# A change to a kernel

A Trainium2 kernel in Tile for eight cores. Each change is traced through the code before it is run; then its result is given, and at the end why.

## The inputs

From the reference program:

~~~python
kernel_name = 'mk_adaln_d1_jaxref_r8_0be8da'
~~~

The reference program's inputs, by name, type and shape, before any split over the cores:

~~~text
L0_attn_x: bfloat16 [8, 512, 128]
L0_attn_pre_norm_w: bfloat16 [128]
L0_attn_conv_w: bfloat16 [128, 1, 4]
L0_attn_conv_b: bfloat16 [128]
L0_attn_w_a: bfloat16 [128, 128]
L0_attn_w_i: bfloat16 [128, 128]
L0_attn_w_v: bfloat16 [128, 128]
L0_attn_out_proj_w: bfloat16 [128, 128]
L0_attn_decay_bias: bfloat16 [128]
L0_attn_ffn_norm_w: bfloat16 [128]
L0_attn_w_gate_up: bfloat16 [1024, 128]
L0_attn_w_down: bfloat16 [128, 512]
L0_ffn_gamma: bfloat16 [128]
L0_ffn_beta: bfloat16 [128]
L0_ffn_Wr: bfloat16 [128, 8]
L0_ffn_br: bfloat16 [8]
L0_ffn_W1: bfloat16 [8, 128, 512]
L0_ffn_b1: bfloat16 [8, 512]
L0_ffn_W2: bfloat16 [8, 512, 128]
L0_ffn_b2: bfloat16 [8, 128]
L0_c: bfloat16 [8, 128]
L0_wmod: bfloat16 [128, 768]
~~~

## The kernel

This version passes the check below.

~~~python
from contextlib import ExitStack
from concourse import mybir
from concourse.masks import make_identity
F32 = mybir.dt.float32
BF = mybir.dt.bfloat16
ALU = mybir.AluOpType
ACT = mybir.ActivationFunctionType
AX = mybir.AxisListType
ET = mybir.EngineType
ALL = ("core_a", "core_b", "hbm")
LNEXP = "natural_log_exp_and_others"
def input_shard_spec():
    return {"L0_attn_x": (ALL, None, None), "L0_c": (ALL, None)}
def kernel(tc, ins, outs):
    nc = tc.nc
    pe, act, dve, pool, sp = nc.tensor, nc.scalar, nc.vector, nc.gpsimd, nc.sync
    out = outs[0]
    g = lambda k: ins[k][(slice(None),) * len(ins[k].shape)]
    with ExitStack() as es:
        sb = es.enter_context(tc.sbuf_pool(name="sb", bufs=1))
        ps = es.enter_context(tc.psum_pool(name="ps", bufs=1))
        def S(shape, dt, name):
            return sb.tile(shape, dt, name=name)
        def bank(tag, bufs, shape=(128, 512), dt=F32):
            return ps.tile(list(shape), dt, name=tag, tag=tag, bufs=bufs)
        W = lambda: bank("w", 4)
        TR = lambda: bank("tr", 1, (128, 512), BF)
        HV = lambda t_, h: t_[:, 256 * h:256 * h + 256]
        es.enter_context(tc.manual_schedule(engines={ET.PE, ET.Activation, ET.DVE, ET.Pool, ET.SP}))
        def load(t_, src):
            sp.dma_start(out=t_, in_=src)
        def col(k):
            t_ = S([128, 1], BF, "c_" + k)
            src = g(k)
            load(t_[:], src.rearrange("a d -> d a") if len(src.shape) == 2 else src.rearrange("(d a) -> d a", a=1))
            return t_
        x_sb = S([128, 2, 2, 128], BF, "x_sb")
        xv = g("L0_attn_x")[0].rearrange("(h p j) d -> p h j d", p=128, j=2)
        load(x_sb[:, 0], xv[:, 0])
        load(x_sb[:, 1], xv[:, 1])
        cT = col("L0_c")
        wmod = S([128, 768], BF, "wmod")
        load(wmod[:, 0:256], g("L0_wmod")[:, 0:256])
        wq = S([128, 3, 128], BF, "wq")
        for i, k in enumerate(["L0_attn_w_v", "L0_attn_w_a", "L0_attn_w_i"]):
            load(wq[:, i, :], g(k))
        load(wmod[:, 256:768], g("L0_wmod")[:, 256:768])
        cw = S([128, 4], BF, "cw")
        load(cw[:], g("L0_attn_conv_w").rearrange("d a k -> d (a k)"))
        pnw = col("L0_attn_pre_norm_w")
        cvb = col("L0_attn_conv_b")
        dcb = col("L0_attn_decay_bias")
        wo = S([128, 128], BF, "wo")
        load(wo[:], g("L0_attn_out_proj_w"))
        wgu = S([128, 2, 4, 128], BF, "wgu")
        load(wgu[:], g("L0_attn_w_gate_up").rearrange("(h p c) d -> p h c d", h=2, c=4))
        fnw = col("L0_attn_ffn_norm_w")
        wd = S([128, 128, 4], BF, "wd")
        load(wd[:], g("L0_attn_w_down").rearrange("d (p c) -> d p c", c=4))
        w1 = S([128, 8, 128, 4], BF, "w1")
        w2 = S([128, 8, 4, 128], BF, "w2")
        b1 = S([128, 8, 4], BF, "b1")
        load(w2[:, 0:4], g("L0_ffn_W2")[0:4].rearrange("e (p c) h -> p e c h", c=4))
        load(b1[:], g("L0_ffn_b1").rearrange("e (p c) -> p e c", c=4))
        load(w2[:, 4:8], g("L0_ffn_W2")[4:8].rearrange("e (p c) h -> p e c h", c=4))
        b2 = S([8, 128], BF, "b2")
        load(b2[:], g("L0_ffn_b2"))
        load(w1[:, 0:4], g("L0_ffn_W1")[0:4].rearrange("e d (p c) -> d e p c", c=4))
        gam = col("L0_ffn_gamma")
        bet = col("L0_ffn_beta")
        wr = S([128, 8], BF, "wr")
        load(wr[:], g("L0_ffn_Wr"))
        br = S([128, 8], BF, "br")
        load(br[:], g("L0_ffn_br").rearrange("(a e) -> a e", a=1).to_broadcast([128, 8]))
        load(w1[:, 4:8], g("L0_ffn_W1")[4:8].rearrange("e d (p c) -> d e p c", c=4))
        act.preload_act_table_set(LNEXP)
        om = S([128, 128], BF, "om")
        dve.memset(om[:], 1.0 / 128)
        junk = S([128, 512], BF, "junk")
        dve.memset(junk[:], 0.0)
        ident = S([128, 128], BF, "ident")
        make_identity(nc, ident[:])
        identf = S([128, 128], F32, "identf")
        pool.tensor_copy(identf[:], ident[:])
        eln = S([128, 1], F32, "eln")
        dve.memset(eln[:], 1e-5)
        erm = S([128, 1], F32, "erm")
        dve.memset(erm[:], 1e-6)
        hnT = S([128, 515], BF, "hnT")
        dve.memset(hnT[:, 0:3], 0.0)
        ones1 = S([1, 128], BF, "ones1")
        dve.memset(ones1[:], 1.0)
        onesc = S([128, 256], F32, "onesc")
        pool.memset(onesc[:], 1.0)
        rb1 = S([128, 8, 4], BF, "rb1")
        def warm(n, cols=256):
            t_ = bank("jk", 1)
            for _ in range(n):
                pe.matmul(t_[:, 0:cols], om[:], junk[:, 0:cols], start=True, stop=True)
        warm(12)
        xs = lambda h, j: x_sb[:, h, j, :]
        mv = S([128, 2, 2, 2], F32, "mv")
        st = S([128, 2, 2, 6], F32, "st")
        lnv = S([128, 2, 2], F32, "lnv")
        rs = S([128, 2, 2], F32, "rs")
        z = S([128, 2, 2, 128], F32, "z")
        ce_ = S([128, 1], F32, "ce_")
        sc_ = S([128, 1], BF, "sc_")
        mod = S([128, 6], F32, "mod")
        sa, ca, ga, sb_, cb, gb = [mod[:, i:i + 1] for i in range(6)]
        def stats(h):
            for j in range(2):
                dve.bn_stats(st[:, h, j, :], xs(h, j))
            for j in range(2):
                dve.bn_aggr(mv[:, h, j, :], st[:, h, j, :])
        def rstd(h):
            act.activation(lnv[:, h], mv[:, h, :, 1], ACT.Ln, bias=eln[:])
            act.activation(rs[:, h], lnv[:, h], ACT.Exp, scale=-0.5)
        hT = S([128, 512], F32, "hT")
        hb = S([128, 512], BF, "hb")
        sq = S([128, 512], BF, "sq")
        lnr = S([128, 512], F32, "lnr")
        R = S([128, 512], F32, "R")
        tj = lambda ap: ap.rearrange("d (p j) -> d j p", j=2)
        zps = [None, None]
        def znorm(h, j):
            dve.tensor_scalar(z[:, h, j], xs(h, j), mv[:, h, j, 0:1], rs[:, h, j:j + 1], op0=ALU.subtract, op1=ALU.mult)
        def ztr(h):
            zps[h] = W()
            for j in range(2):
                pe.transpose(zps[h][:, j * 128:(j + 1) * 128], z[:, h, j], identf[:])
        def hmod(h):
            dve.tensor_scalar(tj(HV(hT, h)), zps[h][:, 0:256].rearrange("d (j p) -> d j p", j=2), ca, sa, op0=ALU.mult, op1=ALU.add)
        def rms(h, src, dst, eps, lnt, Rt):
            mp_ = W()
            pe.matmul(mp_[:, 0:256], om[:], HV(dst, h), start=True, stop=True)
            act.activation(HV(lnt, h), mp_[:, 0:256], ACT.Ln, bias=eps[:])
            act.activation(HV(Rt, h), HV(lnt, h), ACT.Exp, scale=-0.5)
        stats(0)
        stats(1)
        act.activation(lnv[:, 0], mv[:, 0, :, 1], ACT.Ln, bias=eln[:])
        act.activation(ce_[:], cT[:], ACT.Exp, scale=-1.0)
        act.activation(rs[:, 0], lnv[:, 0], ACT.Exp, scale=-0.5)
        rstd(1)
        dve.tensor_scalar(ce_[:], ce_[:], 1.0, None, op0=ALU.add)
        znorm(0, 0)
        dve.reciprocal(ce_[:], ce_[:])
        znorm(0, 1)
        dve.tensor_tensor(sc_[:], ce_[:], cT[:], op=ALU.mult)
        znorm(1, 0)
        znorm(1, 1)
        xT = S([128, 512], BF, "xT")
        xtp = ps.tile([128, 512], BF, name="xo", tag="xo", bufs=2)
        for h in range(2):
            for j in range(2):
                pe.transpose(xtp[:, 256 * h + 128 * j:256 * h + 128 * j + 128], xs(h, j), ident[:])
        mp = W()
        mpb = bank("xo", 2)
        def modcol(i, o):
            one = i in (1, 4)
            pe.matmul(o, wmod[:, 128 * i:128 * i + 128], sc_[:], start=True, stop=not one)
            if one:
                pe.matmul(o, ones1[:], ones1[:, 0:1], start=False, stop=True)
        ztr(0)
        for i in range(2):
            modcol(i, mp[:, i:i + 1])
        dve.tensor_copy(mod[:, 0:2], mp[:, 0:2])
        wqp = TR()
        for j in range(3):
            pe.transpose(wqp[:, j * 128:(j + 1) * 128], wq[:, j, :], ident[:])
        ztr(1)
        hmod(0)
        hmod(1)
        for i in range(2, 6):
            modcol(i, mpb[:, i:i + 1])
        warm(5)
        wqT = S([128, 3, 128], BF, "wqT")
        act.copy(xT[:].rearrange("d (h p j) -> d h j p", h=2, j=2), xtp[:].rearrange("d (h j p) -> d h j p", h=2, j=2))
        act.copy(wqT[:].rearrange("p a b -> p (a b)"), wqp[:, 0:384])
        act.activation(HV(sq, 0), HV(hT, 0), ACT.Square)
        act.activation(HV(sq, 1), HV(hT, 1), ACT.Square)
        mp_ = [W(), W()]
        for h in range(2):
            pe.matmul(mp_[h][:, 0:256], om[:], HV(sq, h), start=True, stop=True)
            warm(2)
        act.activation(HV(lnr, 0), mp_[0][:, 0:256], ACT.Ln, bias=erm[:])
        act.activation(HV(lnr, 1), mp_[1][:, 0:256], ACT.Ln, bias=erm[:])
        act.activation(HV(R, 0), HV(lnr, 0), ACT.Exp, scale=-0.5)
        act.activation(HV(R, 1), HV(lnr, 1), ACT.Exp, scale=-0.5)
        act.preload_act_table_set("sigmoid_and_others")
        scw = S([128, 4], F32, "scw")
        dve.tensor_tensor(scw[:], cw[:], pnw[:].to_broadcast([128, 4]), op=ALU.mult)
        wk = S([128, 4, 3, 128], BF, "wk")
        def taps(k):
            dve.tensor_scalar(wk[:, k].rearrange("p a b -> p (a b)"), wqT[:].rearrange("p a b -> p (a b)"), scw[:, k:k + 1], None, op0=ALU.mult)
        dve.tensor_copy(mod[:, 2:6], mpb[:, 2:6])
        for k in range(4):
            taps(k)
        woT = S([128, 3, 128], BF, "woT")
        wot0 = bank("tr", 1)
        pe.matmul(wot0[:, 0:128], wo[:], ident[:], start=True, stop=True)
        dve.tensor_copy(woT[:, 0], wot0[:, 0:128])
        bias = S([128, 3], F32, "bias")
        bp = W()
        for j in range(3):
            pe.matmul(bp[:, j:j + 1], wqT[:, j, :], cvb[:], start=True, stop=True)
        warm(3)
        for h in range(2):
            dve.tensor_tensor(hnT[:, 3 + 256 * h:259 + 256 * h], HV(hT, h), HV(R, h), op=ALU.mult)
        Cm = S([128, 128], BF, "Cm")
        pool.tensor_tensor(Cm[:], ident[:], om[:], op=ALU.subtract)
        for h in range(2):
            pool.tensor_copy(HV(hb, h), HV(hT, h))
        sgn = S([128, 2], F32, "sgn")
        m2 = mod[:, 2:6:3]
        pool.tensor_scalar(sgn[:], m2, 0.0, 2.0, op0=ALU.is_ge, op1=ALU.mult)
        pool.tensor_scalar(sgn[:], sgn[:], -1.0, None, op0=ALU.add)
        pool.tensor_tensor(m2, m2, sgn[:], op=ALU.mult)
        pool.tensor_scalar(m2, m2, 0.25, None, op0=ALU.max)
        pool.tensor_tensor(m2, m2, sgn[:], op=ALU.mult)
        gbc = S([128, 2, 128], BF, "gbc")
        gs = S([128, 2], F32, "gs")
        pool.tensor_copy(gs[:, 0:1], gb)
        pool.tensor_tensor(gs[:, 1:2], gb, sb_, op=ALU.mult)
        gc = S([128, 1], F32, "gc")
        pool.tensor_tensor(gc[:], gb, cb, op=ALU.mult)
        sbc = S([128, 1], BF, "sbc")
        pool.tensor_copy(sbc[:], sb_)
        fnwf = S([128, 1], F32, "fnwf")
        pool.tensor_copy(fnwf[:], fnw[:])
        gbe = S([128, 2], F32, "gbe")
        b1f = S([128, 8, 4], F32, "b1f")
        dga = S([128, 128], BF, "dga")
        dgaC = S([128, 128], BF, "dgaC")
        dve.tensor_copy(bias[:], bp[:, 0:3])
        dve.tensor_tensor(bias[:, 1:2], bias[:, 1:2], dcb[:], op=ALU.add)
        dve.tensor_scalar(dga[:], ident[:], ga, None, op0=ALU.mult)
        dve.tensor_scalar(dgaC[:], Cm[:], ga, None, op0=ALU.mult)
        dve.tensor_copy(gbc[:], gs[:].unsqueeze(2).to_broadcast([128, 2, 128]))
        a = S([128, 512], F32, "a")
        ig = S([128, 512], F32, "ig")
        iv = S([128, 512], F32, "iv")
        a2 = S([128, 512], F32, "a2")
        def gate(h, j, q, c0=0):
            for k in range(4):
                pe.matmul(q[:, c0:c0 + 256], wk[:, k, j, :], hnT[:, k + 256 * h:k + 256 * h + 256], start=(k == 0), stop=(k == 3))
            return q
        qa0 = gate(0, 1, W())
        qa1 = gate(1, 1, W())
        qi0 = gate(0, 2, W())
        qi1 = gate(1, 2, W())
        gp = bank("xo", 2)
        pe.matmul(gp[:, 0:128], gbc[:, 0], ident[:], start=True, stop=True)
        pe.matmul(gp[:, 128:256], gbc[:, 1], ident[:], start=True, stop=True)
        pe.matmul(gp[:, 256:257], Cm[:], sbc[:], start=True, stop=True)
        wop = bank("xo", 2)
        qv = bank("tr", 1)
        for h in range(2):
            gate(h, 0, qv, 256 * h)
        pe.matmul(wop[:, 0:128], wo[:], dgaC[:], start=True, stop=True)
        pe.matmul(wop[:, 128:256], wo[:], dga[:], start=True, stop=True)
        gpa = S([128, 257], BF, "gpa")
        gbb, sgb = gpa[:, 0:128], gpa[:, 128:256]
        csb = S([128, 1], F32, "csb")
        act.activation(HV(a, 0), qa0[:, 0:256], ACT.Sigmoid, bias=bias[:, 1:2])
        act.activation(HV(a, 1), qa1[:, 0:256], ACT.Sigmoid, bias=bias[:, 1:2])
        act.activation(HV(ig, 0), qi0[:, 0:256], ACT.Sigmoid, bias=bias[:, 2:3])
        act.activation(HV(ig, 1), qi1[:, 0:256], ACT.Sigmoid, bias=bias[:, 2:3])
        act.copy(gpa[:], gp[:, 0:257])
        act.copy(csb[:], gp[:, 256:257])
        act.preload_act_table_set("sqrt_and_others")
        ac = S([128, 512], F32, "ac")
        cd = S([128, 512], F32, "cd")
        w = S([128, 512], F32, "w_")
        s_ = S([128, 512], F32, "s_")
        rec = S([128, 512], BF, "rec")
        def decay(h):
            for n in range(4):
                if h == 0 and n % 2 == 0:
                    dve.tensor_scalar(HV(ac, n // 2), HV(a, n // 2), 1e-10, None, op0=ALU.max)
                c0 = 256 * h + 64 * n
                dve.tensor_tensor_scan(cd[:, c0:c0 + 64], ac[:, c0:c0 + 64], onesc[:, 0:64], 1e10, op0=ALU.mult, op1=ALU.mult)
        decay(0)
        decay(1)
        for h in range(2):
            pool.tensor_tensor(HV(a2, h), HV(a, h), HV(a, h), op=ALU.mult)
        for h in range(2):
            dve.scalar_tensor_tensor(HV(iv, h), HV(qv, h), bias[:, 0:1], HV(ig, h), op0=ALU.add, op1=ALU.mult)
        wguT = S([128, 2, 4, 128], BF, "wguT")
        wdT = S([128, 4, 128], BF, "wdT")
        wdTc = S([128, 4, 128], BF, "wdTc")
        wgp = [ps.tile([128, 512], BF, name="w", tag="w", bufs=4), ps.tile([128, 512], BF, name="xo", tag="xo", bufs=2)]
        wdp = bank("tr", 1)
        for hf in range(2):
            for c in range(4):
                pe.transpose(wgp[hf][:, c * 128:(c + 1) * 128], wgu[:, hf, c, :], ident[:])
        for c in range(4):
            pe.matmul(wdp[:, c * 128:(c + 1) * 128], wd[:, :, c], dgaC[:], start=True, stop=True)
        for h in range(2):
            act.activation(HV(w, h), HV(a2, h), ACT.Sqrt, scale=-1.0, bias=1.0)
        act.preload_act_table_set(LNEXP)
        for h in range(2):
            dve.scalar_tensor_tensor(HV(cd, h), HV(cd, h), 1.0, HV(iv, h), op0=ALU.min, op1=ALU.mult)
        for h in range(2):
            dve.scalar_tensor_tensor(HV(s_, h), HV(w, h), 1e-4, HV(cd, h), op0=ALU.max, op1=ALU.mult)
        dve.tensor_tensor_scan(HV(rec, 0), HV(ac, 0), HV(s_, 0), 0.0, op0=ALU.mult, op1=ALU.add)
        dve.tensor_tensor_scan(HV(rec, 1), HV(ac, 1), HV(s_, 1), rec[:, 255:256], op0=ALU.mult, op1=ALU.add)
        pool.tensor_copy(gbe[:, 0:1], gam[:])
        pool.tensor_copy(gbe[:, 1:2], bet[:])
        pool.tensor_copy(b1f[:], b1[:])
        Mcb = S([128, 128], BF, "Mcb")
        pool.tensor_scalar(rb1[:], b1[:], 0.0, None, op0=ALU.max)
        w2g = S([128, 8, 4, 128], BF, "w2g")
        for e in range(8):
            pool.tensor_tensor(w2g[:, e], w2[:, e], gbb.unsqueeze(1).to_broadcast([128, 4, 128]), op=ALU.mult)
        sq2 = S([128, 512], BF, "sq2")
        lnr2 = S([128, 512], F32, "lnr2")
        R2 = S([128, 512], F32, "R2")
        hn2T = S([128, 512], BF, "hn2T")
        x1s, m2, xos = [], [], []
        def xo_pre(h):
            xo = bank("xo", 2)
            xos.append(xo)
            pe.matmul(xo[:, 0:256], dgaC[:], HV(hb, h), start=True, stop=False)
            pe.matmul(xo[:, 0:256], Cm[:], HV(xT, h), start=False, stop=False)
            pe.matmul(xo[:, 0:256], woT[:, 1], HV(rec, h), start=False, stop=False)
        for h in range(2):
            x1s.append(W())
            pe.matmul(x1s[h][:, 0:256], ident[:], HV(hb, h), start=True, stop=False)
            if h == 0:
                warm(10)
            pe.matmul(x1s[h][:, 0:256], woT[:, 0], HV(rec, h), start=False, stop=True)
            act.activation(HV(sq2, h), x1s[h][:, 0:256], ACT.Square)
            if h == 0:
                act.copy(woT[:, 1:3].rearrange("p a b -> p (a b)"), wop[:, 0:256])
            m2.append(W())
            warm(1)
            pe.matmul(m2[h][:, 0:256], om[:], HV(sq2, h), start=True, stop=True)
        for h in range(2):
            dve.tensor_scalar(wguT[:, h].rearrange("p a b -> p (a b)"), wgp[h][:], fnwf[:], None, op0=ALU.mult)
        dve.tensor_copy(wdTc[:].rearrange("p a b -> p (a b)"), wdp[:])
        wdp2 = bank("tr", 1)
        for c in range(4):
            pe.matmul(wdp2[:, c * 128:(c + 1) * 128], wd[:, :, c], dga[:], start=True, stop=True)
        xo_pre(0)
        warm(2)
        for h in range(2):
            act.activation(HV(lnr2, h), m2[h][:, 0:256], ACT.Ln, bias=erm[:])
        for h in range(2):
            act.activation(HV(R2, h), HV(lnr2, h), ACT.Exp, scale=-0.5)
        for h in range(2):
            dve.tensor_tensor(HV(hn2T, h), x1s[h][:, 0:256], HV(R2, h), op=ALU.mult)
        dve.tensor_copy(wdT[:].rearrange("p a b -> p (a b)"), wdp2[:])
        dgc = S([128, 128], BF, "dgc")
        dve.tensor_scalar(dgc[:], ident[:], gc[:], None, op0=ALU.mult)
        dve.tensor_scalar(Mcb[:], Cm[:], cb, None, op0=ALU.mult)
        act.preload_act_table_set("silu_and_others")
        av = S([128, 4, 512], BF, "av")
        ces = [(e, c) for e in range(8) for c in range(4)]
        tk = lambda ap, h, j: tj(HV(ap, h))[:, j, :]
        xcb = S([128, 512], BF, "xcb")
        sq3 = S([128, 512], BF, "sq3")
        lnr3 = S([128, 512], F32, "lnr3")
        R3 = S([128, 512], F32, "R3")
        zb = S([128, 512], BF, "zb")
        sq4 = S([128, 512], BF, "sq4")
        lnr4 = S([128, 512], F32, "lnr4")
        R4 = S([128, 512], F32, "R4")
        xh = S([128, 512], BF, "xh")
        xnT = S([128, 512], BF, "xnT")
        hc, hd, m3, m4 = xos, [None, None], [None, None], [None, None]
        def b2_sq3(h):
            dve.tensor_copy(HV(xcb, h), hc[h][:, 0:256])
            dve.tensor_tensor(HV(sq3, h), HV(xcb, h), HV(xcb, h), op=ALU.mult)
            m3[h] = W()
            pe.matmul(m3[h][:, 0:256], om[:], HV(sq3, h), start=True, stop=True)
        def b2_ln3(h):
            act.activation(HV(lnr3, h), m3[h][:, 0:256], ACT.Ln, bias=eln[:])
        def b2_exp3(h):
            act.activation(HV(R3, h), HV(lnr3, h), ACT.Exp, scale=-0.5)
            dve.tensor_tensor(HV(zb, h), hc[h][:, 0:256], HV(R3, h), op=ALU.mult)
            hd[h] = W()
            pe.matmul(hd[h][:, 0:256], Mcb[:], HV(zb, h), start=True, stop=True)
        def b2_sq4(h):
            act.activation(HV(sq4, h), hd[h][:, 0:256], ACT.Square, bias=csb[:])
            m4[h] = W()
            pe.matmul(m4[h][:, 0:256], om[:], HV(sq4, h), start=True, stop=True)
        def b2_ln4(h):
            act.activation(HV(lnr4, h), m4[h][:, 0:256], ACT.Ln, bias=eln[:])
        def b2_exp4(h):
            act.activation(HV(R4, h), HV(lnr4, h), ACT.Exp, scale=-0.5)
            dve.scalar_tensor_tensor(HV(xh, h), hd[h][:, 0:256], csb[:], HV(R4, h), op0=ALU.add, op1=ALU.mult)
        bs = [None]
        def bs_mm(h, lhs, rhs, stop=False):
            for j in range(2):
                t = 2 * h + j
                pe.matmul(bs[0][:, t * 128:(t + 1) * 128], lhs(j), rhs(j), start=False, stop=stop)
        def glu(h, c):
            gp = W()
            pe.matmul(gp[:, 0:256], wguT[:, 0, c, :], HV(hn2T, h), start=True, stop=True)
            pe.matmul(gp[:, 256:512], wguT[:, 1, c, :], HV(hn2T, h), start=True, stop=True)
            sl = sb.tile([128, 256], F32, name="sl", tag="sl", bufs=4)
            act.activation(sl[:], gp[:, 0:256], ACT.Silu)
            dve.tensor_tensor(HV(av[:, c], h), sl[:], gp[:, 256:512], op=ALU.mult)
        glu(0, 0)
        glu(0, 1)
        glu(0, 2)
        glu(0, 3)
        xo_pre(1)
        for c in range(4):
            glu(1, c)
        act.preload_act_table_set(LNEXP)
        cp = bank("tr", 1)
        def cemm(n):
            for _ in range(n):
                e, c = ces.pop(0)
                pe.matmul(cp[:, e:e + 1], w2g[:, e, c, :], rb1[:, e, c:c + 1], start=(c == 0), stop=(c == 3))
        def bs_av(h, c0, c1):
            for c in range(c0, c1):
                bs_mm(h, lambda j: tk(av[:, c], h, j), lambda j: wdT[:, c, :])
        for c in range(4):
            pe.matmul(xos[0][:, 0:256], wdTc[:, c, :], HV(av[:, c], 0), start=False, stop=(c == 3))
        for c in range(4):
            pe.matmul(xos[1][:, 0:256], wdTc[:, c, :], HV(av[:, c], 1), start=False, stop=(c == 3))
        pe.matmul(cp[:, 8:16], b2[:], ident[0:8, 0:8], start=True, stop=True)
        cemm(8)
        warm(3)
        b2_sq3(0)
        cemm(4)
        b2_sq3(1)
        b2_ln3(0)
        b2_ln3(1)
        cemm(20)
        warm(2)
        bs[0] = bank("jk", 1)
        pe.matmul(bs[0][:].rearrange("p (a b) -> p a b", a=4), om[:], sgb.unsqueeze(1).to_broadcast([128, 4, 128]), start=True, stop=False)
        for h in range(2):
            bs_mm(h, lambda j: ident[:], lambda j: xs(h, j))
        b2_exp3(0)
        b2_exp3(1)
        ce = S([128, 8], F32, "ce")
        cb2 = S([128, 8], F32, "cb2")
        tot = S([128, 1], F32, "tot")
        ddT = S([128, 8], F32, "ddT")
        dd = S([8, 128], BF, "dd")
        dve.tensor_copy(ce[:], cp[:, 0:8])
        dve.scalar_tensor_tensor(cb2[:], cp[:, 8:16], gb, ce[:], op0=ALU.mult, op1=ALU.add)
        dve.reduce_sum(tot[:], cb2[:], axis=AX.X)
        dve.tensor_scalar(ddT[:], ce[:], -1.0, tot[:], op0=ALU.mult, op1=ALU.add)
        for h in range(2):
            bs_mm(h, lambda j: tk(hb, h, j), lambda j: dga[:])
        b2_sq4(0)
        b2_sq4(1)
        b2_ln4(0)
        b2_ln4(1)
        for h in range(2):
            bs_mm(h, lambda j: tk(rec, h, j), lambda j: woT[:, 2])
        bs_av(0, 0, 4)
        bs_av(1, 0, 4)
        for h in range(2):
            bs_mm(h, lambda j: tk(zb, h, j), lambda j: dgc[:])
        ddp = bank("tr", 1)
        pe.transpose(ddp[0:8, 0:128], ddT[:], identf[:])
        b2_exp4(0)
        b2_exp4(1)
        for h in range(2):
            dve.tensor_scalar(HV(xnT, h), HV(xh, h), gbe[:, 0:1], gbe[:, 1:2], op0=ALU.mult, op1=ALU.add)
        act.copy(dd[:], ddp[0:8, 0:128])
        lg = S([128, 4, 8], F32, "lg")
        t8 = S([128, 4, 8], F32, "t8")
        G = S([128, 4, 8], F32, "G")
        mk = S([128, 4, 8], F32, "mk")
        sm = S([128, 4], F32, "sm")
        GT = S([8, 512], BF, "GT")
        bc = lambda ap: ap.to_broadcast([128, 4, 8])
        lp = bank("xo", 2)
        def logits():
            for h in range(2):
                for j in range(2):
                    t = 2 * h + j
                    pe.matmul(lp[:, t * 8:t * 8 + 8], tk(xnT, h, j), wr[:], start=True, stop=True)
        def router(k):
            if k == 0:
                dve.tensor_tensor(lg[:], lp[:, 0:32].rearrange("p (a b) -> p a b", a=4), br[:].unsqueeze(1).to_broadcast([128, 4, 8]), op=ALU.add)
                for t in range(4):
                    dve.max(t8[:, t], lg[:, t])
            elif k == 1:
                dve.tensor_tensor(mk[:], lg[:], bc(t8[:, :, 1:2]), op=ALU.is_ge)
                dve.tensor_tensor(lg[:], lg[:], bc(t8[:, :, 0:1]), op=ALU.subtract)
            elif k == 2:
                act.activation(G[:], lg[:], ACT.Exp)
            elif k == 3:
                dve.reduce_sum(sm[:], G[:], axis=AX.X)
                dve.reciprocal(sm[:], sm[:])
                dve.tensor_tensor(G[:], G[:], mk[:], op=ALU.mult)
                dve.tensor_tensor(G[:], G[:], bc(sm[:].unsqueeze(2)), op=ALU.mult)
        h1s = {}
        osb = S([128, 4, 128], BF, "osb")
        acc = S([128, 4, 128], F32, "acc")
        def cols(hs):
            return (0, 512) if len(hs) == 2 else (256 * hs[0], 256 * hs[0] + 256)
        def up_(e, hs, on_dve=(2,), after=None):
            lo, hi = cols(hs)
            h1 = sb.tile([128, 4, 512], BF, name="h1", tag="h1", bufs=4)
            for c in range(4):
                q = W()
                pe.matmul(q[:, 0:hi - lo], w1[:, e, :, c], xnT[:, lo:hi], start=True, stop=True)
                if c in on_dve:
                    dve.tensor_scalar(h1[:, c, lo:hi], q[:, 0:hi - lo], b1f[:, e, c:c + 1], 0.0, op0=ALU.add, op1=ALU.max)
                else:
                    act.activation(h1[:, c, lo:hi], q[:, 0:hi - lo], ACT.Relu, bias=b1f[:, e, c:c + 1])
                if after is not None:
                    after(c)
            h1s[e] = h1
        def down(e, hs, tag="xo"):
            h1 = h1s[e]
            y = bank(tag, 2 if tag == "xo" else 1)
            for h in hs:
                for j in range(2):
                    t = 2 * h + j
                    for c in range(4):
                        pe.matmul(y[:, t * 128:(t + 1) * 128], tk(h1[:, c], h, j), w2g[:, e, c, :],
                                  start=(c == 0), stop=(c == 3))
            return y
        def gating(e, hs, y):
            for h in hs:
                for j in range(2):
                    t = 2 * h + j
                    dve.scalar_tensor_tensor((osb if e == 7 else acc)[:, t], y[:, t * 128:(t + 1) * 128], G[:, t, e:e + 1],
                                             acc[:, t], op0=ALU.mult, op1=ALU.add)
        H0, H1, HB = (0,), (1,), (0, 1)
        every = S([128, 2, 8, 256], BF, "every")
        def gtr():
            gtp = bank("tr", 1)
            for t in range(4):
                pe.transpose(gtp[0:8, t * 128:(t + 1) * 128], G[:, t, :], identf[:])
            act.copy(GT[:], gtp[0:8, :])
        def base():
            for h in range(2):
                bs_mm(h, lambda j: GT[:, (2 * h + j) * 128:(2 * h + j + 1) * 128], lambda j: dd[:])
            pe.matmul(bs[0][:], ones1[:], junk[0:1, :], start=False, stop=True)
            act.copy(acc[:].rearrange("p a b -> p (a b)"), bs[0][:])
        logits()
        up_(0, HB, (1,), lambda c: router(0) if c == 1 else router(1) if c == 3 else None)
        up_(1, HB, (1,), lambda c: router(2) if c == 0 else router(3) if c == 1 else None)
        y0 = down(0, HB)
        up_(2, HB, (1, 3))
        gtr()
        base()
        y1 = down(1, HB)
        gating(0, HB, y0)
        up_(3, HB)
        gating(1, HB, y1)
        for e in (2, 3):
            y = down(e, HB)
            up_(e + 2, HB)
            gating(e, HB, y)
        y = down(4, HB)
        up_(6, HB)
        gating(4, HB, y)
        y5 = [down(5, H0), down(5, H1, "tr")]
        up_(7, HB)
        gating(5, H0, y5[0])
        gating(5, H1, y5[1])
        for e, h, tag in ((6, H0, "xo"), (7, H0, "xo"), (6, H1, "tr"), (7, H1, "jk")):
            gating(e, h, down(e, h, tag))
        with tc.collective(replica_groups=[list(range(8))], shared_outs=[every[:, 0], every[:, 1]], sems=2) as cc:
            for h in range(2):
                mine = osb[:, 2 * h:2 * h + 2].rearrange("p a b -> p (a b)")
                inc = cc.remote_dma_broadcast_einops(every[:, h], mine, remote_sem=cc.sems[h], repeat="R p f -> S p R f")
                cc.wait_inc(cc.sems[h], inc, acquire=[every[:, h]])
        for h in range(2):
            for r_ in range(0, 8, 4):
                sp.dma_start(out=out[r_:r_ + 4].rearrange("b (h p j) d -> p b h j d", h=2, j=2)[:, :, h],
                             in_=every[:, h, r_:r_ + 4, :].rearrange("p b (j d) -> p b j d", j=2))
~~~

## The check

Each version is built for the chip and then run in the instruction-level simulator with its race detector on. The run must end, and the outputs must be finite and agree with the reference within bounds. A version can fail by a data race, a semaphore race, a deadlock, NaN or inf, wrong values, a read of memory that it has not written, or a refusal by the build. The simulator fills memory that was never written with NaN and refuses most reads of bytes that still belong to an earlier tile. Tile gives a tile its slot at its first write; tiles of one tag take their slots in the order in which the code first writes them, while other ready work may be reordered; a deadlock over slots is found when the kernel is built.

## Change 1, to the kernel above

~~~diff
--- before.py
+++ after.py
@@ -1,6 +1,7 @@
 from contextlib import ExitStack
 from concourse import mybir
 from concourse.masks import make_identity
+from concourse.replica_groups import PhysicalAddress, get_dma_mask_from_physical, logical_to_physical_core_id
 F32 = mybir.dt.float32
 BF = mybir.dt.bfloat16
 ALU = mybir.AluOpType
@@ -93,6 +94,11 @@
         onesc = S([128, 256], F32, "onesc")
         pool.memset(onesc[:], 1.0)
         rb1 = S([128, 8, 4], BF, "rb1")
+        pieces = [(0, 2), (2, 4)]
+        every = [S([128, 8, 128 * (b - a)], BF, f"every{a}") for a, b in pieces]
+        osb = lambda t: next(ev[:, 0, 128 * (t - a):128 * (t - a) + 128] for ev, (a, b) in zip(every, pieces) if a <= t < b)
+        for ev in every:
+            pool.memset(ev[:, 1:8], 0.0)
         def warm(n, cols=256):
             t_ = bank("jk", 1)
             for _ in range(n):
@@ -495,7 +501,6 @@
                 dve.tensor_tensor(G[:], G[:], mk[:], op=ALU.mult)
                 dve.tensor_tensor(G[:], G[:], bc(sm[:].unsqueeze(2)), op=ALU.mult)
         h1s = {}
-        osb = S([128, 4, 128], BF, "osb")
         acc = S([128, 4, 128], F32, "acc")
         def cols(hs):
             return (0, 512) if len(hs) == 2 else (256 * hs[0], 256 * hs[0] + 256)
@@ -526,10 +531,9 @@
             for h in hs:
                 for j in range(2):
                     t = 2 * h + j
-                    dve.scalar_tensor_tensor((osb if e == 7 else acc)[:, t], y[:, t * 128:(t + 1) * 128], G[:, t, e:e + 1],
+                    dve.scalar_tensor_tensor(osb(t) if e == 7 else acc[:, t], y[:, t * 128:(t + 1) * 128], G[:, t, e:e + 1],
                                              acc[:, t], op0=ALU.mult, op1=ALU.add)
         H0, H1, HB = (0,), (1,), (0, 1)
-        every = S([128, 2, 8, 256], BF, "every")
         def gtr():
             gtp = bank("tr", 1)
             for t in range(4):
@@ -564,12 +568,19 @@
         gating(5, H1, y5[1])
         for e, h, tag in ((6, H0, "xo"), (7, H0, "xo"), (6, H1, "tr"), (7, H1, "jk")):
             gating(e, h, down(e, h, tag))
-        with tc.collective(replica_groups=[list(range(8))], shared_outs=[every[:, 0], every[:, 1]], sems=2) as cc:
-            for h in range(2):
-                mine = osb[:, 2 * h:2 * h + 2].rearrange("p a b -> p (a b)")
-                inc = cc.remote_dma_broadcast_einops(every[:, h], mine, remote_sem=cc.sems[h], repeat="R p f -> S p R f")
-                cc.wait_inc(cc.sems[h], inc, acquire=[every[:, h]])
-        for h in range(2):
+        with tc.collective(replica_groups=[list(range(8))], shared_outs=[ev[:, 1:8] for ev in every], sems=len(pieces)) as cc:
+            for arm in tc.SwitchCoreId([ET.Pool], n=128):
+                rank = arm.logical % 8
+                first = arm.logical - rank
+                pa = [PhysicalAddress.from_phys(logical_to_physical_core_id(first + k)) for k in range(8)]
+                mask = [get_dma_mask_from_physical(pa[k].phys, pa[0].phys) if k else 0 for k in range(8)]
+                for sem, ev in zip(cc.sems, every):
+                    if rank:
+                        cc.remote_dma(ev[:, rank], ev[:, 0], remote_sem=sem, pid=pa[0].pnc, routing_id=pa[0].rid, dma_engine_mask=mask[rank])
+                    else:
+                        cc.wait_entry_barrier(synchronizes=[ev[:, 1:8]])
+                        cc.wait_inc(sem, sum(m.bit_count() for m in mask), acquire=[ev[:, 1:8]])
+        for (a, b), ev in zip(pieces, every):
             for r_ in range(0, 8, 4):
-                sp.dma_start(out=out[r_:r_ + 4].rearrange("b (h p j) d -> p b h j d", h=2, j=2)[:, :, h],
-                             in_=every[:, h, r_:r_ + 4, :].rearrange("p b (j d) -> p b j d", j=2))
+                sp.dma_start(out=out[r_:r_ + 4].rearrange("b (h p j) d -> p b h (j d)", h=2, j=2)[:, :, a // 2, 128 * (a % 2):128 * (a % 2 + b - a)],
+                             in_=ev[:, r_:r_ + 4, :])
~~~

### Trace

1. The diff, hunk by hunk.
 - Import: `PhysicalAddress`, `get_dma_mask_from_physical`, `logical_to_physical_core_id`.
 - Setup: `pieces`, a list `every` of two tiles `every0` and `every2`, each [128, 8, 256] BF; `osb` becomes a function; two Pool memsets of `ev[:, 1:8]`.
 - Removed: tiles `osb` [128, 4, 128] and the old `every` [128, 2, 8, 256].
 - `gating`: the output for `e == 7` becomes `osb(t)`.
 - Exchange: an eight-way broadcast becomes a gather into rank 0, in a Pool switch over core ids, with two semaphores.
 - Output: the store loop runs over pieces, with a new `out` view.

2. Space and names. The old tiles took 2·8·256·2 = 8192 bytes plus 1024 bytes per partition; the new ones take 2·8·256·2 = 8192. SBUF use falls by 1 KiB. No PSUM tag or bank is touched. The comprehension variables `a, b` have their own scope. The last loop, `for (a, b), ev in zip(pieces, every)`, rebinds the kernel's `a`, which was the [128, 512] gate tile read through the closure in `decay`. Those calls ran earlier in the trace, so the rebinding reaches no reader.

3. `osb(t)`. For t=0: piece (0, 2), columns 0:128 of `every0[:, 0]`. For t=1: columns 128:256. For t=2: the first piece fails `a <= t < b`, so piece (2, 4) gives columns 0:128 of `every2[:, 0]`; t=3 gives 128:256. Each is [128, 128] BF in SBUF, the shape and dtype of the old operand. DVE writes it from a PSUM `y`, an SBUF scalar of `G` and SBUF `acc`; only one tensor input is in PSUM, as the Trainium skill's PSUM page requires.

4. Order of those writes. The final loop gates (6, H0), (7, H0), (6, H1), (7, H1). At e=7, H0 fills `every0[:, 0]`; at e=7, H1 fills `every2[:, 0]`. All four tiles t are written once, before the collective is traced. The removed `osb` has no other reader: the old `mine` went with the broadcast.

5. Memsets. `pool.memset(ev[:, 1:8], 0.0)` covers 7·256 = 1792 elements per partition, SBUF on GpSimd, which is legal. Together with slot 0 from DVE, all eight slots of both tiles are written locally on every core. A store of `ev[:, r_:r_ + 4, :]` on a core that receives nothing therefore reads zeros and its own slot, not unwritten memory.

6. Does rank 0's memset race with arriving data? Rank 3 writes `ev[:, 3]` at rank 0, where that core's Pool earlier wrote zeros. The bytes are declared in `shared_outs=[ev[:, 1:8] for ev in every]`, so the collective's ready signal stands for them; the memset is a local access traced before it. The sender has to wait for that signal. `cc.remote_dma` prints no wait of its own; neither did `remote_dma_broadcast_einops` in the passing code, and its internals are not printed. Rank 0 sends nothing and names `cc.wait_entry_barrier(synchronizes=[ev[:, 1:8]])`. The printed structure puts readiness before data, though a sender's wait sits in an unseen line.

7. Arms. `SwitchCoreId([ET.Pool], n=128)` gives, for logical 0: rank 0, first 0. Logical 3: rank 3, first 0, sends `ev[:, 0]` to `ev[:, 3]` of `pa[0]`. Logical 7: rank 7, slot 7, the last valid index. Logical 8 starts the next group with rank 0, first 8. Destination and source are both [128, 256] BF. Each slot 1 to 7 has one writer, so no two senders overlap.

8. Semaphores. `mask` has entry 0 equal to 0 and entries 1 to 7 from the pair (sender, rank 0). Sender k uses `mask[rank]`, the same entry that rank 0 sums in `sum(m.bit_count() for m in mask)`. The Trainium skill's DMA page says that each participating engine posts +1 after its data, and that only the full count means everything landed. If each remote transfer posts one per mask bit, rank 0 waits for exactly seven full counts. Could a second transfer fill the count early? Each sender makes one transfer per semaphore, and piece 1 uses `cc.sems[1]`, so no increment from another piece meets the wait. The sum is reached only when all seven are complete.

9. Deadlock. Ranks 1 to 7 need rank 0's readiness and their own slot 0; rank 0 needs their increments. Rank 0's ready signal depends on its memsets at the head of the Pool stream, not on its wait. Rank 0 runs barrier, wait for piece 0, barrier, wait for piece 1, while senders issue piece 0 then piece 1 without waiting for rank 0 to consume anything. No cycle closes. Whether the second `wait_entry_barrier` call is accepted is not shown by any printed line; it names a different tile.

10. Instruction neighbours. The switch is on Pool, whose earlier work (`w2g`, `rb1`, `gbe`) is long before and does not depend on the exchange. The closing SP stores read `ev`, which the arm acquires with `acquire=[ev[:, 1:8]]`, so on rank 0 they come after both waits. On the other ranks the stores read slot 0 alongside the outgoing transfer: two reads, no conflict. No DMA transpose appears, so the transpose hazard with remote writes does not arise.

11. Output view. `"b (h p j) d -> p b h (j d)"` merges j (stride 128) and d (stride 1) into one run of 256. Piece (0, 2): h = 0, columns 0:256. Piece (2, 4): a//2 = 1, a%2 = 0, so h = 1, columns 0:256. Both sides are [128, 4, 256]; r_ = 0 and 4 cover slots 0 to 7. Column 128·j + d matches t = 2h + j from step 3. Row r of `out` gets rank r's slice, as before.

12. What do ranks 1 to 7 store? Rank 3 writes its own result into `out[0]` and zeros into `out[1:8]`. These values are finite but not the full result. Only rank 0 holds the gathered output. The inputs are sharded by `input_shard_spec`; no line declares an output spec, and the check says only that outputs agree with the reference. If every core's copy is compared, this gives wrong values with certainty. If the first core's copy is the output, it is right. The comparison line is left out, so the printed lines cannot settle it. The zero fill does keep every other core's stores finite and initialised.

13. Weighing. Shapes, slots, semaphore totals and space close. The riskiest new access is the remote write into memset slots 1 to 7, closed by the `shared_outs` declaration and rank 0's summed wait. The main doubt is step 12: wrong values if replicas are compared. Second is a race or refusal within the unprinted remote-DMA machinery. No fault is proved by the printed lines, so the forecast is a pass with reserve.

Verdict before the run: it passes the check (chance of passing: 64 in 100).

### Result

The version passed the check.

## Why change 1 passed

A near version read memory that it had not written, or went out of bounds:

~~~text
concourse.bass_interp.WorkerFailure: Worker process crashed during simulation: 2 (exit code 1), 7 (exit code 1)
Worker 2 raised RuntimeError: Attempt to read data for sbuf tensor every0_690 (id: 118) accessed memory that's partially uninitialized
(The other workers' errors are in this exception's `raised`, and on stderr.)
~~~

From that version to this one:

~~~diff
--- before.py
+++ after.py
@@ -95,4 +95,9 @@
         pool.memset(onesc[:], 1.0)
         rb1 = S([128, 8, 4], BF, "rb1")
+        pieces = [(0, 2), (2, 4)]
+        every = [S([128, 8, 128 * (b - a)], BF, f"every{a}") for a, b in pieces]
+        osb = lambda t: next(ev[:, 0, 128 * (t - a):128 * (t - a) + 128] for ev, (a, b) in zip(every, pieces) if a <= t < b)
+        for ev in every:
+            pool.memset(ev[:, 1:8], 0.0)
         def warm(n, cols=256):
             t_ = bank("jk", 1)
@@ -530,7 +535,4 @@
                                              acc[:, t], op0=ALU.mult, op1=ALU.add)
         H0, H1, HB = (0,), (1,), (0, 1)
-        pieces = [(0, 2), (2, 4)]
-        every = [S([128, 8, 128 * (b - a)], BF, f"every{a}") for a, b in pieces]
-        osb = lambda t: next(ev[:, 0, 128 * (t - a):128 * (t - a) + 128] for ev, (a, b) in zip(every, pieces) if a <= t < b)
         def gtr():
             gtp = bank("tr", 1)
~~~

The place most likely to break is the store loop, which every core runs:

`in_=ev[:, r_:r_ + 4, :]`

It reads all eight slots of both tiles. DVE writes only slot 0, through `osb(t)`. Slots 1 to 7 receive remote data on rank 0 alone, because senders target `pa[0]`. On the other seven cores nothing but

`pool.memset(ev[:, 1:8], 0.0)`

writes those slots before the store. The near version had no such line. Its workers 2 and 7 crashed; the one error printed, worker 2's, is a read of `every0_690`, "partially uninitialized". Both are nonzero ranks, and a partly written tile fits slot 0 filled and slots 1 to 7 untouched. The reading instruction is not named, but the SP store is the only printed line that reads slots 1 to 7, since the send reads only `ev[:, 0]`. The rule comes from the check and the message: a store may not read unwritten SBUF.

On rank 0, the wait declared by `cc.wait_inc` executes nothing by default. It holds this core's later reads of `acquire=[ev[:, 1:8]]` until the announced count, the sum of the mask bits. The stores after the join therefore see all seven arrivals. The memset is traced before the collective that lists the same bytes in `shared_outs`. The simulator's detector reported no race there; the chip was not run.

The trace in hindsight. The forecast was right. Step 5 decided it: the memset covers what seven cores would otherwise store unwritten.

Step 9 is false in "Rank 0 runs barrier, wait for piece 0, barrier, wait for piece 1": `cc.wait_inc` by default only declares, so no Pool wait for piece 0 precedes the second barrier. Its absence of a cycle stands. Step 10 overstates the order in "they come after both waits": each tile has its own `acquire` and semaphore, so the first piece's stores are held only for that piece's count. Step 7 says "Logical 8 starts the next group", true of the 128 arms, though only one group of eight is run.

The result settles that the second `wait_entry_barrier` is accepted and that step 12's zeros on other cores pass the comparison. Steps 6, 8 and 12 rested partly on left-out lines: the sender's readiness, the increments per mask bit and the output comparison.

To carry over. When an all-core broadcast becomes a gather into one core, check that every other core still running the full store has locally written all slots it reads, and that the gathering core's acquired buffers cover the remote slots.
